# A change to a kernel

A Trainium2 kernel in raw Bass. Each change is traced through the code before it is run; then its result is given, and at the end why.

## The inputs

From the reference program:

~~~python
kernel_name = 'mk_dlrm_tower_d1_rec_r8_01dc1e'
~~~

The reference program's inputs, by name, type and shape:

~~~text
dense_ctx: float32 [1024, 16]
ids: int32 [1024, 32]
tbl_0: float32 [125000, 16]
tbl_1: float32 [1250, 16]
tbl_2: float32 [1000, 16]
tbl_3: float32 [125000, 16]
tbl_4: float32 [125000, 16]
tbl_5: float32 [1250, 16]
tbl_6: float32 [12500, 16]
tbl_7: float32 [1250, 16]
tbl_8: float32 [1000, 16]
tbl_9: float32 [1000, 16]
tbl_10: float32 [1250, 16]
tbl_11: float32 [125000, 16]
tbl_12: float32 [1250, 16]
tbl_13: float32 [12500, 16]
tbl_14: float32 [1250, 16]
tbl_15: float32 [1250, 16]
tbl_16: float32 [1000, 16]
tbl_17: float32 [1000, 16]
tbl_18: float32 [12500, 16]
tbl_19: float32 [125000, 16]
tbl_20: float32 [125000, 16]
tbl_21: float32 [1250, 16]
tbl_22: float32 [125000, 16]
tbl_23: float32 [125000, 16]
tbl_24: float32 [12500, 16]
tbl_25: float32 [125000, 16]
tbl_26: float32 [125000, 16]
tbl_27: float32 [125000, 16]
tbl_28: float32 [12500, 16]
tbl_29: float32 [125000, 16]
tbl_30: float32 [12500, 16]
tbl_31: float32 [1000, 16]
W_top1: float32 [272, 512]
b_top1: float32 [512]
W_top2: float32 [512, 256]
b_top2: float32 [256]
W_top3: float32 [256, 1]
L0_rec_W0: float32 [128, 1024]
L0_rec_b0: float32 [128]
L0_rec_W1: float32 [128, 2048]
L0_rec_b1: float32 [128]
L0_rec_W2: float32 [128, 2048]
L0_rec_b2: float32 [128]
~~~

## The kernel

This version passes the check below. Lines that stand in the diff are not repeated here, as marked.

~~~python
from contextlib import ExitStack
import concourse.bass as bass
from concourse import mybir
ALU = mybir.AluOpType
ACT = mybir.ActivationFunctionType
F32 = mybir.dt.float32
F32R = mybir.dt.float32r
I32 = mybir.dt.int32
U32 = mybir.dt.uint32
P = 128
FIELDS = 32
EMBED = 16
HALF = 64
QUAD = 4
COLS = QUAD * P
TILES_PER_BLOCK = EMBED // QUAD
ITEM = 2
GROUP = 4
CHUNKS = FIELDS * HALF // P
GROUPS = CHUNKS // GROUP
ITEMS = CHUNKS // ITEM
XROWS = FIELDS + FIELDS // 2
DENSE = 16
TOP1, TOP2 = 512, 256
def number(t):
    return TILES_PER_BLOCK * t[0] + t[1]
def after(t, n):
# ... lines 28 to 74 stand in the diff
    BLOCKS = batch // P
# ... lines 76 to 82 stand in the diff
        def ps(name, shape):
# ... lines 84 to 97 stand in the diff
        bias1 = sb("bias1", [P, 1])
        bias_sum = sb("bias_sum", [P, 2])
        neg_bias = sb("neg_bias", [P, 2])
        bias_all = sb("bias_all", [P, 2])
        bt1 = sb("bt1", [P, TOP1 // P])
        bt2 = sb("bt2", [P, TOP2 // P])
# ... lines 104 to 126 stand in the diff
        h0 = [ps(f"h0_{p}", [P, COLS]) for p in range(2)]
        h1 = ps("h1", [P, COLS])
        xT = ps("xT", [P, COLS])
        prep = [bank[:, :].rearrange("p (a b) -> p a b", b=P) for bank in y2]
        s_ids = sem("s_ids")
        s_w0 = sem("s_w0")
        s_w1 = sem("s_w1")
        s_w2 = sem("s_w2")
# ... lines 135 to 164 stand in the diff
        s_sum1 = sem("s_sum1")
        s_sum2 = sem("s_sum2")
        s_fold = sem("s_fold")
        s_z = sem("s_z")
        s_top = sem("s_top")
        s_relu = sem("s_relu")
        s_row = sem("s_row")
        s_out = sem("s_out")
        flat = lambda ap: ap.rearrange("p a b -> p (a b)")
        w1_raw = flat(spread[0][:, 0:4, :])
        w2_raw = flat(spread[0][:, 4:8, :])
# ... lines 176 to 186 stand in the diff
            sp.dma_start(ids_sb[:, :, :], ids.rearrange("(n p) f -> p n f", p=P)).then_inc(s_ids, 16)
            sp.dma_start(w0_raw, w0[:, :]).then_inc(s_w0, 16)
# ... lines 189 to 196 stand in the diff
                sp.dma_start(to, of.rearrange("(p a) -> p a", a=1)).then_inc(s_biases, 16)
            def load_factors(t):
                sp.wait_ge(s_xrows, number(t) + 1)
                sp.dma_start(xcols[number(t)], xrows[:, :]).then_inc(s_xcols, 16)
# ... lines 201 to 207 stand in the diff
                                         [[COLS, FIELDS], [GROUP * COLS, GROUP], [1, COLS]])
                                 ).then_inc(s_shifted, 16)
                sp.dma_start(shifted_tail[:, :], x[FIELDS // 2:XROWS, :]).then_inc(s_shifted, 16)
# ... lines 211 to 236 stand in the diff
                             y_rows[n][0:1, :]).then_inc(s_out, 16)
            sp.wait_ge(s_out, 32)
        @block.gpsimd
        def _(pool):
            pool.memset(ident[:, :], 0.0).then_inc(s_ones, 1)
            pool.wait_ge(s_ones, 1)
            pool.affine_select(out=ident[:, :], in_=ident[:, :], compare_op=ALU.not_equal, fill=1.0,
                               base=0, pattern=[[-1, P]], channel_multiplier=1).then_inc(s_ident, 1)
            pool.wait_ge(s_ids, 16)
            def next_ids(b):
# ... lines 247 to 279 stand in the diff
            with pool.Fori(0, BLOCKS - 2) as i:
                for k in range(START, START + TILES_PER_BLOCK):
                    slot((i, k))
            for k in range(START, 2 * TILES_PER_BLOCK + 1):
                slot((BLOCKS - 2, k))
        @block.tensor
        def _(pe):
            def turn(n, chunks, rows, source):
                if n >= 2:
                    pe.wait_ge(s_stored, n - 1)
                for c in range(chunks):
                    last = pe.transpose(prep[n % 2][0:rows, c, :], source(c), ident[:, :])
                last.then_inc(s_turned, 1)
            pe.wait_ge(s_ident, 1)
            pe.wait_ge(s_sym, 6)
            turn(0, GROUP, P, lambda c: w0_dist[:, P * c:P * (c + 1)])
            turn(1, 1, FIELDS, lambda c: w0_dist[:, P * GROUP:P * GROUP + FIELDS])
            pe.wait_ge(s_w1, 32)
            for g in range(GROUPS):
                turn(2 + g, GROUP, P, lambda c: w1_raw[:, P * (GROUP * g + c):P * (GROUP * g + c + 1)])
# ... lines 300 to 368 stand in the diff
                for k in range(START, START + TILES_PER_BLOCK):
                    slot((i, k))
# ... lines 371 to 378 stand in the diff
                for m in range(TOP1 // P):
                    if step >= len(banks):
                        pe.wait_ge(s_relu, step - len(banks) + 1)
                    bank = banks[step % len(banks)]
                    cols = slice(P * m, P * (m + 1))
                    pe.matmul(bank[:, :], wt1[:, 0, cols], z_kept[:, rows], start=True, stop=False)
                    pe.matmul(bank[:, :], wt1[:, 1, cols], z_last[:, rows], start=False, stop=False)
                    pe.matmul(bank[:, :], wt1_dense[:, cols], denseT[:, rows],
                              start=False, stop=True).then_inc(s_top, 1)
                    step += 1
            for n in range(2):
                pe.wait_ge(s_relu, TOP1 // P * (n + 1))
                for m in range(TOP2 // P):
                    pe.wait_ge(s_relu, step - len(banks) + 1)
                    bank = banks[step % len(banks)]
                    for c in range(TOP1 // P):
                        last = pe.matmul(bank[:, :], wt2[:, c, P * m:P * (m + 1)],
                                         hidden1[:, TOP1 // P * n + c, :], start=(c == 0), stop=(c == TOP1 // P - 1))
                    last.then_inc(s_top, 1)
                    step += 1
            for n in range(2):
                pe.wait_ge(s_relu, 2 * TOP1 // P + TOP2 // P * (n + 1))
                for c in range(TOP2 // P):
                    last = pe.matmul(y2[n][0:1, :], wt3[:, c:c + 1],
                                     hidden2[:, TOP2 // P * n + c, :], start=(c == 0), stop=(c == TOP2 // P - 1))
                last.then_inc(s_top, 1)
        @block.scalar
        def _(act):
            act.wait_ge(s_biases, 5 * 16)
# ... lines 408 to 416 stand in the diff
                act.copy(xrows[:, :], xT[0:XROWS, :]).then_inc(s_xrows, 1)
            def go_on(h, y, half, bias, s_h):
                lanes = slice(half * HALF, half * HALF + HALF)
                for to in (slice(0, HALF), slice(HALF, P)):
# ... lines 421 to 450 stand in the diff
                for k in range(START, START + TILES_PER_BLOCK):
                    slot((i, k))
# ... lines 453 to 459 stand in the diff
                    act.wait_ge(s_top, step + 1)
                    act.activation(hidden1[:, TOP1 // P * n + m, :], banks[step % len(banks)][:, :], ACT.Relu,
                                   bias=bt1[:, m:m + 1]).then_inc(s_relu, 1)
                    step += 1
            for n in range(2):
                for m in range(TOP2 // P):
                    act.wait_ge(s_top, step + 1)
                    act.activation(hidden2[:, TOP2 // P * n + m, :], banks[step % len(banks)][:, :], ACT.Relu,
                                   bias=bt2[:, m:m + 1]).then_inc(s_relu, 1)
                    step += 1
            for n in range(2):
                act.wait_ge(s_top, step + 1)
                act.copy(y_rows[n][0:1, :],
                         y2[n][0:1, :]).then_inc(s_row, 1)
                step += 1
        @block.vector
        def _(dve):
            wide = w0_wide.rearrange("p (f g) -> p f g", g=2 * FIELDS)
            raw = w0_raw.rearrange("p (f g) -> p f g", g=FIELDS)
            dve.wait_ge(s_w0, 16)
            for n in range(2):
                dve.tensor_tensor(wide[:, :, FIELDS * n:FIELDS * (n + 1)], raw, raw.rearrange("p f g -> p g f"),
                                  ALU.add).then_inc(s_sym, 1)
            dve.wait_ge(s_sym, 2)
            def diagonal(ap, width, start, count):
                return bass.AP(ap.tensor, ap.offset + start, [list(ap.ap[0]), [width + 1, count]])
            H = FIELDS // 2
            dve.tensor_copy(w0_dist[:, FIELDS:FIELDS * H].rearrange("p (d f) -> p d f", f=FIELDS),
                            bass.AP(w0_wide.tensor, w0_wide.offset + 1,
                                    [list(w0_wide.ap[0]), [1, H - 1], [2 * FIELDS + 1, FIELDS]])).then_inc(s_sym, 1)
            dve.tensor_copy(w0_dist[:, 0:FIELDS], diagonal(w0_raw, FIELDS, 0, FIELDS)).then_inc(s_sym, 1)
            dve.tensor_copy(w0_dist[:, FIELDS * H:FIELDS * H + H],
# ... lines 492 to 515 stand in the diff
            dve.tensor_scalar(neg_bias[:, :], bias_all[:, :], -1.0, None, ALU.mult).then_inc(s_neg, 1)
            dve.tensor_scalar(bias_sum[:, :], bias_all[:, :], float(EMBED), None, ALU.mult).then_inc(s_neg, 1)
            dve.wait_ge(s_neg, 2)
            dve.wait_ge(s_stored, PREP_GROUPS)
# ... lines 520 to 529 stand in the diff
                    return
                x = shifted if layer == 0 else spread[t[1] % 2]
                b = (xT, h0[t[1] % 2], h1)[layer]
                if layer == 1:
                    if n == 0:
                        dve.wait_ge(s_h0, number(t) + 1)
                    if n % (GROUP // ITEM) == 0:
# ... lines 537 to 553 stand in the diff
                                      ALU.max).then_inc(s_sum, 1)
                else:
                    dve.wait_ge(s_sum, number(t))
# ... lines 557 to 596 stand in the diff
                for k in range(START, START + TILES_PER_BLOCK):
                    slot((i, k))
            for k in range(START, TILES_PER_BLOCK + 1):
                slot((BLOCKS - 1, k))
            sum2((BLOCKS - 1, TILES_PER_BLOCK - 1))
TABLES = FIELDS
def kernel(**inputs):
    import numpy as np
    import concourse.bacc as bacc
    from concourse.bass_utils import run_bass_kernel_spmd
    nc = bacc.Bacc("TRN2", target_bir_lowering=False, num_devices=1)
    arrays = {}
    def dram(name):
        a = np.ascontiguousarray(inputs[name])
        arrays["in_" + name] = a
        return nc.dram_tensor("in_" + name, a.shape, mybir.dt.from_np(a.dtype), kind="ExternalInput").ap()
    batch = inputs["ids"].shape[0]
    tiles = batch // P * TILES_PER_BLOCK
    tables = [dram(f"tbl_{f}") for f in range(TABLES)]
    xcols = nc.dram_tensor("xcols", (tiles, XROWS, COLS), F32, kind="Internal").ap()
    out = nc.dram_tensor("out", (batch, 1), F32, kind="ExternalOutput").ap()
    dlrm_tower(nc, dram("dense_ctx"), dram("ids"), tables, dram("W_top1"), dram("b_top1"),
               dram("W_top2"), dram("b_top2"), dram("W_top3"), dram("L0_rec_W0"), dram("L0_rec_b0"),
               dram("L0_rec_W1"), dram("L0_rec_b1"), dram("L0_rec_W2"), dram("L0_rec_b2"), xcols, out)
    result = run_bass_kernel_spmd(nc, [arrays], core_ids=[0])
    return result.results[0]["out"]
~~~

## The check

Each version is built for the chip and then run in the instruction-level simulator with its race detector on. The run must end, and the outputs must be finite and agree with the reference within bounds. A version can fail by a data race, a semaphore race, a deadlock, NaN or inf, wrong values, a read of memory that it has not written, or a refusal by the build. The simulator fills memory that was never written with NaN and refuses most reads of bytes that still belong to an earlier tile.

## Change 1, to the kernel above

~~~diff
--- before.py
+++ after.py
@@ -28,47 +28,45 @@
     return (t[0], t[1] + n)
 def uses_of_parity(t):
     return TILES_PER_BLOCK // 2 * t[0] + t[1] // 2 + 1
-FIRST1 = 2
-WHERE0 = 3
-SLOT = [(1, j) for j in range(FIRST1)]
-for _j in range(ITEMS):
-    SLOT.append((2, _j))
-    if FIRST1 + _j < ITEMS:
-        SLOT.append((1, FIRST1 + _j))
-    if _j == WHERE0:
-        SLOT += [(0, 0), (0, 1), (0, 2)]
+TAIL = (0, -1)
+SLOT = [(1, 0), (1, 1), (2, 0), (1, 2), (2, 1), (1, 3), TAIL, (0, 0), (2, 2), (1, 4), (0, 1),
+        (2, 3), (1, 5), (2, 4), (1, 6), (2, 5), (1, 7), (2, 6), (2, 7)]
 START = 2
-TAIL = (0, 2)
-WHOLE, SPLIT = 0, 1
-KIND = {0: WHOLE, 1: WHOLE, 2: SPLIT}
-RING = {WHOLE: 5, SPLIT: 4}
-RAW_RING = 2
+WHOLE, BY_POOL, BY_DVE = range(3)
+SPLIT = (BY_POOL, BY_DVE)
+RING = (4, 4, 2)
+RAW_RING = (None, 2, 1)
+LOOKUPS_AFTER = (0, 1, 2, 1, 1, 2, 1)
+def kind_of(item):
+    if item[0] == 1:
+        return WHOLE
+    return BY_DVE if item[0] == 0 or item == (2, 6) else BY_POOL
 def slot_items(n, tiles):
     tile = {0: n + 1, 1: n, 2: n - 1}
     return [x for x in SLOT if 0 <= tile[x[0]] < tiles]
-def kind_items(items, kind):
-    return [x for x in items if KIND[x[0]] == kind and x != TAIL]
+def of_kind(items, kind):
+    return [x for x in items if x != TAIL and kind_of(x) == kind]
 class Plan:
     def __init__(self, tiles):
         self.tiles = tiles
-        self.steady = [len(kind_items(SLOT, kind)) for kind in (WHOLE, SPLIT)]
-        for kind in (WHOLE, SPLIT):
-            assert TILES_PER_BLOCK * self.steady[kind] % RING[kind] == 0
+        self.steady = [len(of_kind(SLOT, kind)) for kind in (WHOLE, *SPLIT)]
+        assert all(TILES_PER_BLOCK * n % ring == 0 for n, ring in zip(self.steady, RING))
+        assert all(TILES_PER_BLOCK * self.steady[kind] % RAW_RING[kind] == 0 for kind in SPLIT)
     def items(self, s):
         return slot_items(number(s), self.tiles) if isinstance(s[0], int) else SLOT
     def before(self, kind, n):
-        return sum(len(kind_items(slot_items(m, self.tiles), kind)) for m in range(-1, n))
+        return sum(len(of_kind(slot_items(m, self.tiles), kind)) for m in range(-1, n))
     def entry(self, s, item):
-        kind = KIND[item[0]]
-        rank = kind_items(self.items(s), kind).index(item)
+        kind = kind_of(item)
+        rank = of_kind(self.items(s), kind).index(item)
         if isinstance(s[0], int):
             return self.before(kind, number(s)) + rank
         return TILES_PER_BLOCK * self.steady[kind] * s[0] + self.before(kind, s[1]) + rank
     def place(self, s, item, ring):
-        kind = KIND[item[0]]
+        kind = kind_of(item)
         if isinstance(s[0], int):
-            return self.entry(s, item) % ring
-        return (self.before(kind, s[1]) + kind_items(SLOT, kind).index(item)) % ring
+            return self.entry(s, item) % ring[kind]
+        return (self.before(kind, s[1]) + of_kind(SLOT, kind).index(item)) % ring[kind]
 def dlrm_tower(nc, dense_ctx, ids, tables, w_top1, b_top1, w_top2, b_top2, w_top3,
                w0, b0, w1, b1, w2, b2, xcols, out):
     batch = ids.shape[0]
@@ -76,7 +74,7 @@
     TILES = BLOCKS * TILES_PER_BLOCK
     assert len(tables) == FIELDS
     plan = Plan(TILES)
-    LAST1, LAST2 = (1, ITEMS - 1), (2, ITEMS - 1)
+    LAST0, LAST1, LAST2 = (0, GROUP // ITEM - 1), (1, ITEMS - 1), (2, ITEMS - 1)
     with ExitStack() as ctx:
         def sb(name, shape, dt=F32):
             return ctx.enter_context(nc.sbuf_tensor(name, shape, dt))
@@ -84,14 +82,12 @@
             return ctx.enter_context(nc.psum_tensor(name, shape, F32))
         def sem(name):
             return ctx.enter_context(nc.semaphore(name))
-        w0T = sb("w0T", [P, GROUP, P])
+        w0T_high = sb("w0T_high", [P, GROUP, P], F32R)
+        w0T_low = sb("w0T_low", [P, GROUP, P], F32R)
         w0T_tail = sb("w0T_tail", [FIELDS, P])
         w1T = sb("w1T", [P, CHUNKS, P])
         w2T_high = sb("w2T_high", [P, CHUNKS, P], F32R)
         w2T_low = sb("w2T_low", [P, CHUNKS, P], F32R)
-        wt1 = sb("wt1", [P, 2, TOP1])
-        wt1_dense = sb("wt1_dense", [DENSE, TOP1])
-        wt2 = sb("wt2", [P, TOP1 // P, TOP2])
         wt3 = sb("wt3", [P, TOP2 // P])
         ident = sb("ident", [P, P])
         bias0 = sb("bias0", [P, 1])
@@ -104,23 +100,24 @@
         ids_sb = sb("ids_sb", [P, BLOCKS, FIELDS], I32)
         ids_now = sb("ids_now", [P, FIELDS], I32)
         looked_up = sb("looked_up", [P, FIELDS, EMBED])
-        emb = sb("emb", [P, EMBED, GROUP, FIELDS])
+        emb = sb("emb", [P, FIELDS, EMBED])
+        four_times = sb("four_times", [P, QUAD, GROUP, FIELDS])
         xrows = sb("xrows", [XROWS, COLS])
         shifted = sb("shifted", [P, GROUP, COLS])
         shifted_tail = sb("shifted_tail", [FIELDS, COLS])
         spread = [sb(f"spread{p}", [P, CHUNKS, COLS]) for p in range(2)]
         prod = [sb(f"prod{r}", [P, ITEM, COLS]) for r in range(RING[WHOLE])]
         prod_tail = sb("prod_tail", [FIELDS, COLS])
-        unsplit = [sb(f"unsplit{r}", [P, ITEM, COLS]) for r in range(RAW_RING)]
-        high = [sb(f"high{r}", [P, ITEM, COLS], F32R) for r in range(RING[SPLIT])]
-        low = [sb(f"low{r}", [P, ITEM, COLS], F32R) for r in range(RING[SPLIT])]
+        unsplit = [None] + [[sb(f"unsplit{kind}{r}", [P, ITEM, COLS]) for r in range(RAW_RING[kind])]
+                            for kind in SPLIT]
+        high = [None] + [[sb(f"high{kind}{r}", [P, ITEM, COLS], F32R) for r in range(RING[kind])]
+                         for kind in SPLIT]
+        low = [None] + [[sb(f"low{kind}{r}", [P, ITEM, COLS], F32R) for r in range(RING[kind])]
+                        for kind in SPLIT]
         acc_kept = sb("acc_kept", [P, COLS])
         acc_last = sb("acc_last", [P, COLS])
-        fold_kept = sb("fold_kept", [P, COLS // 2])
-        fold_last = sb("fold_last", [P, COLS // 2])
         z_kept = sb("z_kept", [P, batch])
         z_last = sb("z_last", [P, batch])
-        denseT = sb("denseT", [DENSE, batch])
         y0 = ps("y0", [P, COLS])
         y1 = ps("y1", [P, COLS])
         y2 = [ps(f"y2_{p}", [P, COLS]) for p in range(2)]
@@ -135,30 +132,31 @@
         s_dense = sem("s_dense")
         s_biases = sem("s_biases")
         s_top_w = sem("s_top_w")
+        s_top_b = sem("s_top_b")
         s_ones = sem("s_ones")
         s_ident = sem("s_ident")
         s_neg = sem("s_neg")
         s_sym = sem("s_sym")
         s_turned = sem("s_turned")
         s_stored = sem("s_stored")
-        s_w2_high = sem("s_w2_high")
+        s_w_high = sem("s_w_high")
+        s_denseT = sem("s_denseT")
         s_now = sem("s_now")
         s_block = sem("s_block")
         s_looked = sem("s_looked")
         s_emb = sem("s_emb")
+        s_four = sem("s_four")
         s_xT = sem("s_xT")
         s_xrows = sem("s_xrows")
         s_xcols = sem("s_xcols")
         s_shifted = sem("s_shifted")
         s_spread = [[sem(f"s_spread{p}{g}") for g in range(GROUPS)] for p in range(2)]
-        s_whole = sem("s_whole")
-        s_whole_used = sem("s_whole_used")
+        s_made = [sem(f"s_made{kind}") for kind in (WHOLE, *SPLIT)]
+        s_high = [None] + [sem(f"s_high{kind}") for kind in SPLIT]
+        s_low = [None] + [sem(f"s_low{kind}") for kind in SPLIT]
+        s_used = [sem(f"s_used{kind}") for kind in (WHOLE, *SPLIT)]
         s_tail = sem("s_tail")
         s_tail_used = sem("s_tail_used")
-        s_raw = sem("s_raw")
-        s_high = sem("s_high")
-        s_low = sem("s_low")
-        s_split_used = sem("s_split_used")
         s_h0 = sem("s_h0")
         s_h1 = sem("s_h1")
         s_sum0 = sem("s_sum0")
@@ -176,11 +174,15 @@
         w0_raw = flat(spread[0][:, 8:10, :])
         w0_wide = flat(spread[0][:, 10:14, :])
         w0_dist = flat(spread[0][:, 14:16, :])
-        dense_raw = shifted[:, 0, 0:BLOCKS * DENSE]
-        hidden1 = spread[0]
+        hidden1 = spread[0][:, 0:8, :]
+        wt1 = spread[0][:, 8:10, :]
+        wt2 = flat(spread[0][:, 10:12, :]).rearrange("p (c n) -> p c n", n=TOP2)
+        wt1_dense = spread[0][0:DENSE, 12, :]
+        denseT = flat(spread[0][0:DENSE, 13:15, :])
+        dense_raw = spread[0][:, 15, 0:BLOCKS * DENSE]
         hidden2 = spread[1]
         y_rows = [acc_kept, acc_last]
-        PREP_GROUPS = 2 + 2 * GROUPS + 2
+        PREP_GROUPS = 2 + 2 * GROUPS
         block = ctx.enter_context(nc.Block())
         @block.sync
         def _(sp):
@@ -189,8 +191,6 @@
             sp.dma_start(w1_raw[0:HALF, :], w1[HALF:P, :]).then_inc(s_w1, 16)
             sp.dma_start(w1_raw[HALF:P, :], w1[0:HALF, :]).then_inc(s_w1, 16)
             sp.dma_start(w2_raw, w2[:, :]).then_inc(s_w2, 16)
-            sp.dma_start(dense_raw.rearrange("p (n c) -> p n c", c=DENSE),
-                         dense_ctx.rearrange("(n p) c -> p n c", p=P)).then_inc(s_dense, 16)
             for to, of in ((bias0[HALF:P, :], b0[HALF:P]), (bias1[0:HALF, :], b1[HALF:P]),
                            (bias_all[0:HALF, 0:1], b0[0:HALF]), (bias_all[HALF:P, 0:1], b1[0:HALF]),
                            (bias_all[:, 1:2], b2)):
@@ -201,7 +201,7 @@
                 sp.wait_ge(s_xcols, 16 * (number(t) + 1))
                 x = xcols[number(t)]
                 if not (isinstance(t[0], int) and number(t) == 0):
-                    sp.wait_ge(s_tail, number(t))
+                    sp.wait_ge(s_made[kind_of(LAST0)], plan.entry(after(t, -2), LAST0) + 1)
                 for j in range(GROUP):
                     sp.dma_start(shifted[FIELDS * j:FIELDS * (j + 1), :, :],
                                  bass.AP(x.tensor, x.offset + j * COLS,
@@ -211,26 +211,30 @@
                 k = t[1]
                 for g in range(GROUPS):
                     if not (isinstance(t[0], int) and number(t) < 2):
-                        sp.wait_ge(s_raw, plan.entry(after(t, -1), (2, GROUP // ITEM * (g + 1) - 1)) + 1)
+                        item = (2, GROUP // ITEM * (g + 1) - 1)
+                        sp.wait_ge(s_made[kind_of(item)], plan.entry(after(t, -1), item) + 1)
                     for half in range(2):
                         sp.dma_start(spread[k % 2][HALF * half:HALF * (half + 1), GROUP * g:GROUP * (g + 1), :],
                                      bass.AP(x.tensor, x.offset + (2 * GROUP * g + half) * COLS,
                                              [[0, HALF], [2 * COLS, GROUP], [1, COLS]])
                                      ).then_inc(s_spread[k % 2][g], 16)
+            sp.dma_start(wt3[:, :], w_top3.rearrange("(c p) n -> p (c n)", p=P), allow_slow_non_contiguous=True).then_inc(s_top_b, 16)
+            sp.dma_start(bt1[:, :], b_top1.rearrange("(c p) -> p c", p=P), allow_slow_non_contiguous=True).then_inc(s_top_b, 16)
+            sp.dma_start(bt2[:, :], b_top2.rearrange("(c p) -> p c", p=P), allow_slow_non_contiguous=True).then_inc(s_top_b, 16)
             sp.wait_ge(s_stored, PREP_GROUPS)
             load_factors((0, 0))
             load_factors((0, 1))
-            sp.dma_start(wt1[:, :, :], w_top1[0:2 * P, :].rearrange("(c p) n -> p c n", p=P)).then_inc(s_top_w, 16)
-            sp.dma_start(wt1_dense[:, :], w_top1[2 * P:2 * P + DENSE, :]).then_inc(s_top_w, 16)
-            sp.dma_start(wt2[:, :, :], w_top2.rearrange("(c p) n -> p c n", p=P)).then_inc(s_top_w, 16)
-            sp.dma_start(wt3[:, :], w_top3.rearrange("(c p) n -> p (c n)", p=P), allow_slow_non_contiguous=True).then_inc(s_top_w, 16)
-            sp.dma_start(bt1[:, :], b_top1.rearrange("(c p) -> p c", p=P), allow_slow_non_contiguous=True).then_inc(s_top_w, 16)
-            sp.dma_start(bt2[:, :], b_top2.rearrange("(c p) -> p c", p=P), allow_slow_non_contiguous=True).then_inc(s_top_w, 16)
             load_factors((0, 2))
             with sp.Fori(0, BLOCKS - 1) as i:
                 for k in range(START, START + TILES_PER_BLOCK):
                     load_factors((i, k + 1))
             load_factors((BLOCKS - 1, START + 1))
+            sp.wait_ge(s_made[kind_of(LAST2)], plan.entry((BLOCKS - 1, TILES_PER_BLOCK - 1), LAST2) + 1)
+            sp.dma_start(dense_raw.rearrange("p (n c) -> p n c", c=DENSE),
+                         dense_ctx.rearrange("(n p) c -> p n c", p=P)).then_inc(s_dense, 16)
+            sp.dma_start(wt1, w_top1[0:2 * P, :].rearrange("(c p) n -> p c n", p=P)).then_inc(s_top_w, 16)
+            sp.dma_start(wt1_dense, w_top1[2 * P:2 * P + DENSE, :]).then_inc(s_top_w, 16)
+            sp.dma_start(wt2, w_top2.rearrange("(c p) n -> p c n", p=P)).then_inc(s_top_w, 16)
             for n in range(2):
                 sp.wait_ge(s_row, n + 1)
                 sp.dma_start(out.rearrange("b a -> a b")[:, TOP1 * n:TOP1 * (n + 1)],
@@ -247,33 +251,41 @@
                 pool.tensor_copy(ids_now[:, :], ids_sb[:, bass.ds(b, 1), :]).then_inc(s_now, 1)
                 pool.wait_ge(s_now, b + 1)
                 pool.sem_inc(s_block, 1)
+            def begin(b):
+                pool.wait_ge(s_looked, 16 * FIELDS * b)
+                pool.wait_ge(s_emb, b)
+                next_ids(b)
             def look_up(f):
                 pool.indirect_dma_start(
                     out=looked_up[:, f, :], out_offset=None, in_=tables[f][:, :],
                     in_offset=bass.IndirectOffsetOnAxis(ap=ids_now[:, f:f + 1].bitcast(U32), axis=0),
                 ).then_inc(s_looked, 16)
             def split_low(s, item):
-                e = plan.entry(s, item)
-                r = plan.place(s, item, RING[SPLIT])
-                pool.wait_ge(s_high, e + 1)
-                pool.tensor_tensor(low[r][:, :, :], unsplit[plan.place(s, item, RAW_RING)][:, :, :],
-                                   high[r][:, :, :].bitcast(F32), ALU.subtract).then_inc(s_low, 1)
+                e, kind = plan.entry(s, item), BY_POOL
+                pool.wait_ge(s_high[kind], e + 1)
+                r = plan.place(s, item, RING)
+                pool.tensor_tensor(low[kind][r][:, :, :], unsplit[kind][plan.place(s, item, RAW_RING)][:, :, :],
+                                   high[kind][r][:, :, :].bitcast(F32), ALU.subtract).then_inc(s_low[kind], 1)
             def slot(s):
-                items = plan.items(s)
-                quarter = (s[1] + 1) % TILES_PER_BLOCK
-                b = s[0] + (s[1] + 1) // TILES_PER_BLOCK + 1
-                look = not isinstance(b, int) or b < BLOCKS
-                if look and quarter == 0:
-                    pool.wait_ge(s_looked, 16 * FIELDS * b)
-                    pool.wait_ge(s_emb, b)
-                    next_ids(b)
-                for n in range(ITEMS):
-                    if (2, n) in items:
-                        split_low(s, (2, n))
-                    if look:
-                        look_up(FIELDS // TILES_PER_BLOCK * quarter + n)
+                quarter = (s[1] + 2) % TILES_PER_BLOCK
+                b = s[0] + (s[1] + 2) // TILES_PER_BLOCK + 1
+                left = list(range(FIELDS // TILES_PER_BLOCK)) if not isinstance(b, int) or b < BLOCKS else []
+                mine = of_kind(plan.items(s), BY_POOL)
+                for n, item in enumerate(mine):
+                    split_low(s, item)
+                    if n == 1 and left and quarter == 0:
+                        begin(b)
+                    if n >= 1:
+                        for _ in range(LOOKUPS_AFTER[n]):
+                            if left:
+                                look_up(FIELDS // TILES_PER_BLOCK * quarter + left.pop(0))
+                for f in left:
+                    look_up(FIELDS // TILES_PER_BLOCK * quarter + f)
             next_ids(0)
             for f in range(FIELDS):
+                look_up(f)
+            begin(1)
+            for f in range(FIELDS // TILES_PER_BLOCK):
                 look_up(f)
             for k in range(-1, START):
                 slot((0, k))
@@ -300,69 +312,79 @@
             pe.wait_ge(s_w2, 16)
             for g in range(GROUPS):
                 turn(2 + GROUPS + g, GROUP, P, lambda c: w2_raw[:, P * (GROUP * g + c):P * (GROUP * g + c + 1)])
-            pe.wait_ge(s_dense, 16)
-            for g in range(2):
-                turn(2 + 2 * GROUPS + g, GROUP, DENSE,
-                     lambda c: dense_raw[:, DENSE * (GROUP * g + c):DENSE * (GROUP * g + c + 1)])
             pe.wait_ge(s_stored, PREP_GROUPS)
             def turn_x(t):
-                q = t[1] % TILES_PER_BLOCK
-                if q == 0:
-                    pe.wait_ge(s_emb, t[0] + t[1] // TILES_PER_BLOCK + 1)
+                pe.wait_ge(s_four, number(t) + 1)
                 if not (isinstance(t[0], int) and number(t) == 0):
                     pe.wait_ge(s_xrows, number(t))
-                    pe.wait_ge(s_tail, number(t))
+                    pe.wait_ge(s_made[kind_of(LAST0)], plan.entry(after(t, -2), LAST0) + 1)
                 for e in range(QUAD):
                     last = pe.transpose(xT[:, P * e:P * (e + 1)],
-                                        emb[:, QUAD * q + e, :, :].rearrange("p a f -> p (a f)"), ident[:, :])
+                                        four_times[:, e, :, :].rearrange("p a f -> p (a f)"), ident[:, :])
                 last.then_inc(s_xT, 1)
+            def accumulator(s, layer):
+                return y2[(s[1] - 1) % 2] if layer == 2 else (y0, y1)[layer]
+            def begin_layer(s, layer):
+                if layer == 0:
+                    pe.wait_ge(s_h0, number(s) + 1)
+                    pe.wait_ge(s_sum0, number(s) + 1)
+                elif layer == 1:
+                    pe.wait_ge(s_h1, number(s))
+                    pe.wait_ge(s_sum1, number(s))
+                elif not isinstance(s[0], int) or number(s) >= 2:
+                    pe.wait_ge(s_sum2, number(s) - 2)
             def multiply(s, item):
                 layer, n = item
-                chunks = range(ITEM * n, ITEM * (n + 1))
+                y = accumulator(s, layer)
                 if item == TAIL:
+                    begin_layer(s, 0)
                     pe.wait_ge(s_tail, number(s) + 2)
-                    pe.matmul(y0[:, :], w0T_tail[:, :], prod_tail[:, :],
-                              start=False, stop=True).then_inc(s_tail_used, 1)
+                    pe.matmul(y[:, :], w0T_tail[:, :], prod_tail[:, :], start=True, stop=False).then_inc(s_tail_used, 1)
                     return
-                if n == 0:
-                    if layer == 0:
-                        pe.wait_ge(s_h0, number(s) + 1)
-                        pe.wait_ge(s_sum0, number(s) + 1)
-                    elif layer == 1:
-                        pe.wait_ge(s_h1, number(s))
-                        pe.wait_ge(s_sum1, number(s))
-                    else:
-                        if not isinstance(s[0], int) or number(s) >= 2:
-                            pe.wait_ge(s_sum2, number(s) - 2)
-                e = plan.entry(s, item)
-                if KIND[layer] == WHOLE:
-                    y, w = (y0, w0T) if layer == 0 else (y1, w1T)
-                    z = prod[plan.place(s, item, RING[WHOLE])]
-                    pe.wait_ge(s_whole, e + 1)
-                    for c in chunks:
-                        last = pe.matmul(y[:, :], w[:, c, :], z[:, c - chunks[0], :], start=(c == 0),
-                                         stop=(item == LAST1 and c == chunks[-1]))
-                    last.then_inc(s_whole_used, 1)
+                if n == 0 and layer > 0:
+                    begin_layer(s, layer)
+                e, kind = plan.entry(s, item), kind_of(item)
+                if kind == WHOLE:
+                    z = prod[plan.place(s, item, RING)]
+                    pe.wait_ge(s_made[kind], e + 1)
+                    for c in range(ITEM):
+                        last = pe.matmul(y[:, :], w1T[:, ITEM * n + c, :], z[:, c, :], start=(n == 0 and c == 0),
+                                         stop=(item == LAST1 and c == ITEM - 1))
+                    last.then_inc(s_used[kind], 1)
                 else:
-                    r = plan.place(s, item, RING[SPLIT])
-                    pe.wait_ge(s_high, e + 1)
-                    for c in chunks:
-                        for w in (w2T_high, w2T_low):
-                            pe.matmul(y2[(s[1] - 1) % 2][:, :], w[:, c, :], high[r][:, c - chunks[0], :],
-                                      start=(c == 0 and w is w2T_high), stop=False)
-                    pe.wait_ge(s_low, e + 1)
-                    for c in chunks:
-                        last = pe.matmul(y2[(s[1] - 1) % 2][:, :], w2T_high[:, c, :], low[r][:, c - chunks[0], :], start=False,
-                                         stop=(item == LAST2 and c == chunks[-1]))
-                    last.then_inc(s_split_used, 1)
+                    z = high[kind][plan.place(s, item, RING)]
+                    pe.wait_ge(s_high[kind], e + 1)
+                    for c in range(ITEM):
+                        for w in ((w0T_high, w0T_low) if layer == 0 else (w2T_high, w2T_low)):
+                            pe.matmul(y[:, :], w[:, ITEM * n + c, :], z[:, c, :],
+                                      start=(layer == 2 and n == 0 and c == 0 and w is w2T_high), stop=False)
+            def multiply_low(s, item):
+                layer, n = item
+                kind = kind_of(item)
+                z = low[kind][plan.place(s, item, RING)]
+                pe.wait_ge(s_low[kind], plan.entry(s, item) + 1)
+                for c in range(ITEM):
+                    last = pe.matmul(accumulator(s, layer)[:, :], (w0T_high if layer == 0 else w2T_high)[:, ITEM * n + c, :],
+                                     z[:, c, :], start=False, stop=(item in (LAST0, LAST2) and c == ITEM - 1))
+                last.then_inc(s_used[kind], 1)
             def slot(s):
                 items = plan.items(s)
-                if (0, 0) in items and (1, 0) not in items:
-                    turn_x(after(s, 1))
+                nxt = after(s, 2)
+                turn_after = (2, 4) if (2, 4) in items else items[-1]
+                waiting = None
                 for item in items:
                     multiply(s, item)
-                    if item == (1, 0) and (0, 0) in items:
-                        turn_x(after(s, 1))
+                    if waiting:
+                        multiply_low(s, waiting)
+                    waiting = item if item != TAIL and kind_of(item) != WHOLE else None
+                    if item == turn_after and (not isinstance(s[0], int) or number(nxt) < TILES):
+                        if waiting and item == items[-1]:
+                            multiply_low(s, waiting)
+                            waiting = None
+                        turn_x(nxt)
+                if waiting:
+                    multiply_low(s, waiting)
+            turn_x((0, 0))
             for k in range(-1, START):
                 slot((0, k))
             with pe.Fori(0, BLOCKS - 1) as i:
@@ -371,8 +393,16 @@
             for k in range(START, TILES_PER_BLOCK + 1):
                 slot((BLOCKS - 1, k))
             banks = [y0, y1, h0[0], h1, xT, h0[1]]
+            pe.wait_ge(s_dense, 16)
+            pe.wait_ge(s_h1, TILES)
+            for b in range(BLOCKS):
+                last = pe.transpose((y0, xT)[b // GROUP][0:DENSE, P * (b % GROUP):P * (b % GROUP + 1)],
+                                    dense_raw[:, DENSE * b:DENSE * (b + 1)], ident[:, :])
+            last.then_inc(s_denseT, 1)
+            pe.wait_ge(s_denseT, 2)
             pe.wait_ge(s_z, 2 * BLOCKS)
-            pe.wait_ge(s_top_w, 6 * 16)
+            pe.wait_ge(s_top_w, 3 * 16)
+            pe.wait_ge(s_top_b, 3 * 16)
             step = 0
             for n in range(2):
                 rows = slice(TOP1 * n, TOP1 * (n + 1))
@@ -408,9 +438,14 @@
             def take_rows(t):
                 b = t[0] + t[1] // TILES_PER_BLOCK
                 act.wait_ge(s_looked, 16 * FIELDS * (b + 1))
+                act.copy(emb[:, :, :], looked_up[:, :, :]).then_inc(s_emb, 1)
+            def repeat_fields(t):
+                q = t[1] % TILES_PER_BLOCK
+                act.wait_ge(s_emb, t[0] + t[1] // TILES_PER_BLOCK + 1)
                 act.wait_ge(s_xT, number(t))
-                act.copy(emb[:, :, :, :], looked_up.rearrange("p f e -> p e f").unsqueeze(2).to_broadcast(
-                    [P, EMBED, GROUP, FIELDS])).then_inc(s_emb, 1)
+                act.copy(four_times[:, :, :, :],
+                         emb[:, :, QUAD * q:QUAD * (q + 1)].rearrange("p f e -> p e f").unsqueeze(2).to_broadcast(
+                             [P, QUAD, GROUP, FIELDS])).then_inc(s_four, 1)
             def take_x(t):
                 act.wait_ge(s_xT, number(t) + 1)
                 act.wait_ge(s_xcols, 16 * number(t))
@@ -421,30 +456,41 @@
                     last = act.activation(h[to, :], y[lanes, :], ACT.Relu, bias=bias[lanes, :])
                 last.then_inc(s_h, 1)
             def split_high(s, item):
-                e = plan.entry(s, item)
-                act.wait_ge(s_raw, e + 1)
-                if not isinstance(e, int) or e >= RING[SPLIT]:
-                    act.wait_ge(s_split_used, e - RING[SPLIT] + 1)
-                act.copy(high[plan.place(s, item, RING[SPLIT])][:, :, :],
-                         unsplit[plan.place(s, item, RAW_RING)][:, :, :]).then_inc(s_high, 1)
+                e, kind = plan.entry(s, item), kind_of(item)
+                act.wait_ge(s_made[kind], e + 1)
+                if not isinstance(e, int) or e >= RING[kind]:
+                    act.wait_ge(s_used[kind], e - RING[kind] + 1)
+                act.copy(high[kind][plan.place(s, item, RING)][:, :, :],
+                         unsplit[kind][plan.place(s, item, RAW_RING)][:, :, :]).then_inc(s_high[kind], 1)
             def slot(s):
                 items = plan.items(s)
-                nxt = after(s, 1)
-                if (0, 0) in items:
+                nxt = after(s, 2)
+                more = not isinstance(s[0], int) or number(nxt) < TILES
+                ready_after = (2, 0) if (2, 0) in items else None
+                if more and not ready_after:
                     if nxt[1] % TILES_PER_BLOCK == 0:
                         take_rows(nxt)
+                    repeat_fields(nxt)
+                for item in items:
+                    if item != TAIL and kind_of(item) != WHOLE:
+                        split_high(s, item)
+                    if more and item == ready_after:
+                        if nxt[1] % TILES_PER_BLOCK == 0:
+                            take_rows(nxt)
+                        repeat_fields(nxt)
+                if LAST0 in items:
+                    act.wait_ge(s_used[kind_of(LAST0)], plan.entry(s, LAST0) + 1)
+                    go_on(h0[(s[1] + 1) % 2], y0, 1, bias0, s_h0)
+                if more:
                     take_x(nxt)
-                for item in items:
-                    if KIND[item[0]] == SPLIT:
-                        split_high(s, item)
-                if (0, 0) in items:
-                    act.wait_ge(s_tail_used, number(nxt) + 1)
-                    go_on(h0[nxt[1] % 2], y0, 1, bias0, s_h0)
-                if (1, 0) in items:
-                    act.wait_ge(s_whole_used, plan.entry(s, LAST1) + 1)
-                    if (2, 0) in items:
-                        act.wait_ge(s_raw, plan.entry(s, LAST2) + 1)
+                if LAST1 in items:
+                    act.wait_ge(s_used[WHOLE], plan.entry(s, LAST1) + 1)
+                    if LAST2 in items:
+                        act.wait_ge(s_made[kind_of(LAST2)], plan.entry(s, LAST2) + 1)
                     go_on(h1, y1, 0, bias1, s_h1)
+            take_rows((0, 0))
+            repeat_fields((0, 0))
+            take_x((0, 0))
             for k in range(-1, START):
                 slot((0, k))
             with act.Fori(0, BLOCKS - 1) as i:
@@ -453,7 +499,10 @@
             for k in range(START, TILES_PER_BLOCK + 1):
                 slot((BLOCKS - 1, k))
             banks = [y0, y1, h0[0], h1, xT, h0[1]]
-            act.wait_ge(s_top_w, 6 * 16)
+            act.wait_ge(s_top_b, 3 * 16)
+            act.wait_ge(s_denseT, 1)
+            act.copy(denseT[:, 0:TOP1], y0[0:DENSE, :])
+            act.copy(denseT[:, TOP1:2 * TOP1], xT[0:DENSE, :]).then_inc(s_denseT, 1)
             step = 0
             for n in range(2):
                 for m in range(TOP1 // P):
@@ -492,24 +541,18 @@
                             diagonal(w0_raw, FIELDS, H, H)).then_inc(s_sym, 1)
             dve.tensor_copy(w0_dist[:, FIELDS * H + H:FIELDS * (H + 1)],
                             diagonal(w0_raw, FIELDS, H * FIELDS, H)).then_inc(s_sym, 1)
-            homes = [w0T[:, :, :], w0T_tail[:, :]]
+            homes = [w0T_high[:, :, :], w0T_tail[:, :]]
             homes += [w1T[:, GROUP * g:GROUP * (g + 1), :] for g in range(GROUPS)]
             homes += [w2T_high[:, GROUP * g:GROUP * (g + 1), :] for g in range(GROUPS)]
-            homes += [denseT[:, TOP1 * g:TOP1 * (g + 1)] for g in range(2)]
+            lows = {0: w0T_low[:, :, :]}
+            lows.update({2 + GROUPS + g: w2T_low[:, GROUP * g:GROUP * (g + 1), :] for g in range(GROUPS)})
             for n, home in enumerate(homes):
                 dve.wait_ge(s_turned, n + 1)
-                if n == 1:
-                    source = prep[1][0:FIELDS, 0, :]
-                elif n >= 2 + 2 * GROUPS:
-                    source = prep[n % 2][0:DENSE, :, :].rearrange("p a b -> p (a b)")
-                else:
-                    source = prep[n % 2][:, :, :]
-                if n in range(2 + GROUPS, 2 + 2 * GROUPS):
-                    g = n - 2 - GROUPS
-                    dve.tensor_copy(home, source).then_inc(s_w2_high, 1)
-                    dve.wait_ge(s_w2_high, g + 1)
-                    dve.tensor_tensor(w2T_low[:, GROUP * g:GROUP * (g + 1), :], source, home.bitcast(F32),
-                                      ALU.subtract).then_inc(s_stored, 1)
+                source = prep[1][0:FIELDS, 0, :] if n == 1 else prep[n % 2]
+                if n in lows:
+                    dve.tensor_copy(home, source).then_inc(s_w_high, 1)
+                    dve.wait_ge(s_w_high, sorted(lows).index(n) + 1)
+                    dve.tensor_tensor(lows[n], source, home.bitcast(F32), ALU.subtract).then_inc(s_stored, 1)
                 else:
                     dve.tensor_copy(home, source).then_inc(s_stored, 1)
             dve.wait_ge(s_biases, 5 * 16)
@@ -520,10 +563,9 @@
             def multiply(s, item):
                 layer, n = item
                 t = after(s, {0: 1, 1: 0, 2: -1}[layer])
-                if item == (0, 0):
+                if item == TAIL:
                     dve.wait_ge(s_shifted, 16 * (GROUP + 1) * (number(t) + 1))
                     dve.wait_ge(s_xT, number(t) + 1)
-                if item == TAIL:
                     dve.wait_ge(s_tail_used, number(t))
                     dve.tensor_tensor(prod_tail[:, :], shifted_tail[:, :], xT[0:FIELDS, :],
                                       ALU.mult).then_inc(s_tail, 1)
@@ -537,17 +579,23 @@
                         dve.wait_ge(s_spread[t[1] % 2][n // (GROUP // ITEM)], 32 * uses_of_parity(t))
                 if item == (2, 0):
                     dve.wait_ge(s_h1, number(t) + 1)
-                e = plan.entry(s, item)
-                if KIND[layer] == WHOLE:
-                    if not isinstance(e, int) or e >= RING[WHOLE]:
-                        dve.wait_ge(s_whole_used, e - RING[WHOLE] + 1)
-                    z, made = prod[plan.place(s, item, RING[WHOLE])], s_whole
+                e, kind = plan.entry(s, item), kind_of(item)
+                if kind == WHOLE:
+                    if not isinstance(e, int) or e >= RING[kind]:
+                        dve.wait_ge(s_used[kind], e - RING[kind] + 1)
+                    z = prod[plan.place(s, item, RING)]
                 else:
-                    if not isinstance(e, int) or e >= RAW_RING:
-                        dve.wait_ge(s_low, e - RAW_RING + 1)
-                    z, made = unsplit[plan.place(s, item, RAW_RING)], s_raw
+                    if not isinstance(e, int) or e >= RAW_RING[kind]:
+                        dve.wait_ge(s_low[kind], e - RAW_RING[kind] + 1)
+                    z = unsplit[kind][plan.place(s, item, RAW_RING)]
                 dve.tensor_tensor(z[:, :, :], x[:, ITEM * n:ITEM * (n + 1), :],
-                                  b[:, :].unsqueeze(1).to_broadcast([P, ITEM, COLS]), ALU.mult).then_inc(made, 1)
+                                  b[:, :].unsqueeze(1).to_broadcast([P, ITEM, COLS]), ALU.mult).then_inc(s_made[kind], 1)
+            def split_low(s, item):
+                e, kind = plan.entry(s, item), BY_DVE
+                dve.wait_ge(s_high[kind], e + 1)
+                r = plan.place(s, item, RING)
+                dve.tensor_tensor(low[kind][r][:, :, :], unsplit[kind][plan.place(s, item, RAW_RING)][:, :, :],
+                                  high[kind][r][:, :, :].bitcast(F32), ALU.subtract).then_inc(s_low[kind], 1)
             def add_up(acc, y, lanes, col, t, s_sum):
                 if t[1] % TILES_PER_BLOCK == 0:
                     dve.tensor_scalar(acc[lanes, :], y[lanes, :], neg_bias[lanes, col:col + 1], None,
@@ -557,40 +605,45 @@
                     dve.scalar_tensor_tensor(out=acc[lanes, :], in0=y[lanes, :],
                                              scalar=neg_bias[lanes, col:col + 1], in1=acc[lanes, :],
                                              op0=ALU.max, op1=ALU.add).then_inc(s_sum, 1)
-            def fold(acc, half, z, col, t, s_sum):
+            def fold(acc, z, col, t, s_sum):
                 b = t[0] + t[1] // TILES_PER_BLOCK
                 dve.wait_ge(s_sum, number(t) + 1)
-                dve.tensor_tensor(half[:, :], acc[:, 0:COLS // 2], acc[:, COLS // 2:COLS],
+                dve.tensor_tensor(acc[:, 0:COLS // 2], acc[:, 0:COLS // 2], acc[:, COLS // 2:COLS],
                                   ALU.add).then_inc(s_fold, 1)
                 dve.wait_ge(s_fold, 2 * b + col + 1)
-                dve.scalar_tensor_tensor(out=z[:, bass.ds(P * b, P)], in0=half[:, 0:P],
-                                         scalar=bias_sum[:, col:col + 1], in1=half[:, P:2 * P],
+                dve.scalar_tensor_tensor(out=z[:, bass.ds(P * b, P)], in0=acc[:, 0:P],
+                                         scalar=bias_sum[:, col:col + 1], in1=acc[:, P:2 * P],
                                          op0=ALU.add, op1=ALU.add).then_inc(s_z, 1)
             KEPT0, KEPT1, ALL = slice(0, HALF), slice(HALF, P), slice(0, P)
             def sum0(t):
-                dve.wait_ge(s_tail_used, number(t) + 1)
+                dve.wait_ge(s_used[kind_of(LAST0)], plan.entry(after(t, -1), LAST0) + 1)
                 add_up(acc_kept, y0, KEPT0, 0, t, s_sum0)
             def sum1(t):
-                dve.wait_ge(s_whole_used, plan.entry(t, LAST1) + 1)
+                dve.wait_ge(s_used[WHOLE], plan.entry(t, LAST1) + 1)
                 add_up(acc_kept, y1, KEPT1, 0, t, s_sum1)
                 if t[1] % TILES_PER_BLOCK == TILES_PER_BLOCK - 1:
                     dve.wait_ge(s_sum0, number(t) + 1)
-                    fold(acc_kept, fold_kept, z_kept, 0, t, s_sum1)
+                    fold(acc_kept, z_kept, 0, t, s_sum1)
             def sum2(t):
-                dve.wait_ge(s_split_used, plan.entry(after(t, 1), LAST2) + 1)
+                dve.wait_ge(s_used[kind_of(LAST2)], plan.entry(after(t, 1), LAST2) + 1)
                 add_up(acc_last, y2[t[1] % 2], ALL, 1, t, s_sum2)
                 if t[1] % TILES_PER_BLOCK == TILES_PER_BLOCK - 1:
-                    fold(acc_last, fold_last, z_last, 1, t, s_sum2)
+                    fold(acc_last, z_last, 1, t, s_sum2)
             def slot(s):
-                items = plan.items(s)
-                for item in items:
+                waiting = None
+                for item in plan.items(s):
                     multiply(s, item)
+                    if waiting:
+                        split_low(s, waiting)
+                    waiting = item if item != TAIL and kind_of(item) == BY_DVE else None
                     if item == (2, 0):
                         sum1(after(s, -1))
-                    if item == (1, 3):
+                    if item == (1, 2):
                         sum0(s)
                     if item == (2, 3) and s[1] >= START:
                         sum2(after(s, -2))
+                if waiting:
+                    split_low(s, waiting)
             for k in range(-1, START):
                 slot((0, k))
             with dve.Fori(0, BLOCKS - 1) as i:
~~~

### Trace

1. Hunks in order.
   - The plan gets a new `SLOT`, kinds WHOLE/BY_POOL/BY_DVE, `RING = (4, 4, 2)` and `RAW_RING = (None, 2, 1)`.
   - Buffers: `w0T_high/low`, a smaller `emb`, `four_times`, and per-kind `unsplit`, `high`, `low`. The top weights and `denseT` move into `spread[0]`, and the fold halves go.
   - Semaphores become `s_made`, `s_high`, `s_low`, `s_used` per kind, plus `s_four`, `s_denseT`, `s_top_b`, `s_w_high`.
   - SP: waits on `s_made`; late loads of dense and top weights.
   - Pool: `begin(b)`, with lookups one quarter earlier.
   - PE: `turn_x` two tiles ahead, TAIL first with `start=True`, `multiply_low` delayed by one item, and the dense transposes at the end.
   - ACT: `repeat_fields`, a new order, and `denseT` copies.
   - DVE: `homes`/`lows`, its own `split_low`, in-place `fold`, moved sums.

2. Constants: TILES_PER_BLOCK = 16/4 = 4, CHUNKS = 16, GROUPS = 4, ITEMS = 8. BLOCKS is 8, since hidden rows use two halves of 512, so TILES = 32. Full slots hold 8 WHOLE, 7 BY_POOL and 3 BY_DVE items: (0,0), (0,1), (2,6). The asserts give 32%4, 28%4, 12%2, 28%2 and 12%1, all 0.

3. Does the symbolic `entry` agree with real counts? BY_DVE counts for slots -1, 0, 1, 2 are 2, 2, 3, 3. For (i,1) with i=1 the formula gives 12+4 = 16, and the real sum over slots -1..4 is 2+2+3+3+3+3 = 16. The lowest symbolic index used is (i,1), in `load_factors`, `sum0`, `sum1` and `sum2`. The counts agree.

4. SBUF bytes per partition:
   - Weights: 4096 + 512 + 3·8192 + 8 = 29192. `ident` 512, ids 1152, small biases 56: 30912.
   - `looked_up`, `emb`, `four_times`, `xrows`: 8192, giving 39104. `shifted` and its tail: 10240, giving 49344.
   - `spread` 65536, giving 114880. `prod` 16384 and its tail 2048: 133312.
   - `unsplit` 3·4096 = 12288: 145600. `high` and `low`, 12·4096 = 49152: 194752.
   - acc 4096 and z 8192: 207040.

   The Trainium skill's page on SBUF gives about 208 KiB = 212992 usable. It fits, about 5.8 KiB below. PSUM: `y0`, `y1`, two `y2`, two `h0`, `h1`, `xT` are eight banks.

5. Preparation: DVE homes n=0..9 and PREP_GROUPS = 10 match. `s_w_high` waits are 1 for n=0 and 2..5 for n=6..9. `turn(n)` waits `s_stored >= n - 1` before reusing `prep[n % 2]`. `turn_x((0, 0))` needs `s_four >= 1`. ACT supplies it after `take_rows` (lookups at 512) and `repeat_fields` (`s_xT >= 0`). `take_x((0, 0))` then gives `s_xrows = 1`, and SP stores `xcols[0]` and fills `shifted`: 5 DMAs, 80 on `s_shifted`. The first slot's inputs therefore arrive.

6. Pool lookups: the prologue issues block 0, `begin(1)`, and 8 lookups of block 1. Slots -1, 0, 1 do quarters 1, 2, 3. Slot 2 does `begin(2)` after the second split, waiting `s_emb >= 2`. ACT's `take_rows` of block 1 in slot 2 follows (2,0), so it is reachable. `LOOKUPS_AFTER` sums to 8.

7. First DVE slot, s = (0,-1), number -1. `slot_items(-1)` uses tile = {0: 0, 1: -1, 2: -2}, so items = [TAIL, (0,0), (0,1)]. Both layer-0 items are BY_DVE. Does a raw ring of one survive neighbours with nothing between them? The loop is:
   `multiply(s, item)`, then `if waiting: split_low(s, waiting)`, then `waiting = item ...`.
   - TAIL: waits `s_shifted >= 80`, `s_xT >= 1`, `s_tail_used >= 0`; writes `prod_tail`; waiting = None.
   - (0,0): e = before(BY_DVE,-1) + 0 = 0, since `range(-1, -1)` is empty. `e >= RAW_RING[kind]` is 0 >= 1, false, so no wait. It writes `unsplit[2][0]` and `s_made2` = 1. waiting = (0,0).
   - (0,1): `multiply` comes first. e = 1 and 1 >= 1 holds, so `dve.wait_ge(s_low[kind], e - RAW_RING[kind] + 1)` is `s_low2 >= 1`.

8. Who increments `s_low2` to 1? Pool's `split_low` fixes `kind = BY_POOL` and touches only `s_low1`. The other incrementer is DVE's `split_low`, which for (0,0) is issued after `multiply(s, (0, 1))` on the same DVE stream. The wait therefore stands in front of its sole producer. Could an earlier increment help? Slot -1 is the first one (`for k in range(-1, START)`), and nothing before it increments `s_low2`.

9. Does the steady slot hide this? In `SLOT`, (0,0) is followed by (2,2), after whose product `split_low` of (0,0) runs; then (1,4), then (0,1). The count is met there. In slot 0, (0,0) is followed by (1,4), also safe. (2,6) is followed by (2,7), a Pool item, so that pair is safe too. The adjacency (0,0),(0,1) arises in slot -1, where layers 1 and 2 have no tile.

10. Consequences elsewhere in slot -1: ACT copies high for (0,0), then waits `s_made2 >= 2`. PE multiplies TAIL and (0,0) high, then waits `s_high2 >= 2` for (0,1). SP's `load_factors((0,1))` waits `s_xrows >= 2`, which ACT's later `take_x` would give. No engine can advance `s_low2`.

11. Remaining places, briefly. `dense_raw` and the top weights land in `spread[0]` after (2,7) of slot 31, whose layer-2 tile is 30, even parity, the last reader. PE's dense transposes into `y0` and `xT` wait `s_h1 >= 32`. That follows DVE's made (1,7) of slot 31, issued after `sum0` there. In-place `fold` of block 0 occurs in `sum1` after (2,0), before `sum0` of the next block's first tile after (1,2). `s_denseT` goes 1 by PE, then 2 by ACT. No fault is found in these.

12. Weighing: the spaces and shapes stand, and no earlier race or unwritten read was found. The self-wait in the first slot is unconditional and independent of timing. The forecast is a deadlock, with DVE stopped on `s_low2 >= 1` in slot -1.

Verdict before the run: it deadlocks (chance of passing: 3 in 100).

### Result

The version deadlocked.

~~~text
DeadlockException: Deadlock detected!
simulate(): machine quiescent with 29 timeline(s) still parked — deadlock:
  core 0 I-1087: parked on SemWait { wait: SyncWait { sync_type: semaphore, id: 137, ant_name: Some("s_high2"), wait_mode: sem_ge_imm, wait_value: Some(2), wait_reg: None }, receive_overhead_ns: 29 }
  core 0 I-2273: parked on SemWait { wait: SyncWait { sync_type: semaphore, id: 135, ant_name: Some("s_made2"), wait_mode: sem_ge_imm, wait_value: Some(2), wait_reg: None }, receive_overhead_ns: 8 }
[cut]
~~~

## Trying a fix

Steps 7 and 8 found this fault. The printed waits, `s_high2` >= 2 and `s_made2` >= 2, belong to PE and ACT as step 10 describes. Both need the product of (0,1), which DVE holds behind its own `s_low2` >= 1. The pending split must precede that product.

~~~diff
--- before.py
+++ after.py
@@ -633,4 +633,7 @@
                 waiting = None
                 for item in plan.items(s):
+                    if waiting and item != TAIL and kind_of(item) == BY_DVE:
+                        split_low(s, waiting)
+                        waiting = None
                     multiply(s, item)
                     if waiting:
~~~

In slot -1 DVE now splits (0,0) once ACT raises `s_high2` to 1, which needs only `s_made2` >= 1. Then `s_low2` is 1 and (0,1) may reuse the single raw buffer. Other slots have no neighbouring BY_DVE items, so their order stays. No count or buffer changes. The remaining risk is a race or wrong value that the early stop hid, most likely in the moved dense part. Chance of passing: 85 in 100.

The patched version failed with a data race.

~~~text
RaceCondition: Single-core race (core 0)
WRITE(acc_kept) without proper synchronization with prior op READ(acc_kept) which is DVE instruction #122, but this WRITE is only synchronized with DVE instructions through #121.
Prior Instruction I-3177 : DVE TensorScalarPtr out=[dt.float32@z_kept_set:R[DVE_tmp_3175][[1024, 128], [1, 128]]] in=[dt.float32@acc_kept_set:[[512, 128], [1, 128]], dt.float32@bias_sum_set:[[2, 128], [1, 1]], dt.float32@acc_kept_set+128:[[512, 128], [1, 128]]] op0=AluOpType.add reverse0=False op1=AluOpType.add reverse1=False apply_transpose=False is_tensor_scalar_addr=False is_scalar_tensor_tensor=True is_tensor_tensor_scan=False negate_second_output=False  update:S[s_z]++1
[cut]
~~~

### A second try, on top of the first

The first fault is gone: the run now passes slot -1 and reaches `fold`, where a second fault that it hid shows. The message names a read of `acc_kept` as DVE instruction #122, raising `s_z`, and a later write covered only through #121. The change dropped the fold halves, so the second instruction of `fold` reads `acc` itself. Its wait on `s_fold` covers only the add before it. In slot 4b+4, `sum1` folds block b, and `sum0` then starts the next block by overwriting `acc_kept` with no wait on `s_z`. `acc_last` has the same gap. Folds alternate kept, last, so the count after one is 2b + col + 1. A wait for it at the end of `fold` covers both accumulators and every later write, and avoids the -1 that a wait in `add_up` would ask for in block 0.

~~~diff
--- before.py
+++ after.py
@@ -615,4 +615,5 @@
                                          scalar=bias_sum[:, col:col + 1], in1=acc[:, P:2 * P],
                                          op0=ALU.add, op1=ALU.add).then_inc(s_z, 1)
+                dve.wait_ge(s_z, 2 * b + col + 1)
             KEPT0, KEPT1, ALL = slice(0, HALF), slice(HALF, P), slice(0, P)
             def sum0(t):
~~~

Only DVE raises `s_z`, once per fold, in the order kept then last of each block. The new wait follows its own producer, so it cannot block, and the increments after it are ordered behind it. It ends at 16, the count that PE awaits. No space changes. The loop's later blocks and the moved dense and top part may not have run before the race stopped the check, so a further hidden fault there is the main risk. Chance of passing: 82 in 100.

The patched version passed the check.

The pass confirms both patches together; neither the `s_z` wait alone nor a chip run was tested. The faults are cured, with more order than needed. "`acc_last` has the same gap" is false: before its next overwrite, `sum2` already waits for PE's use of a (2,7) product that DVE made after that fold. For `acc_kept`, a wait before `sum0`'s overwrite would do; at the end of `fold` it also holds back the products that follow.

## Why change 1 failed

The first rule comes from the code: an in-order stream cannot pass a wait whose increment it issues later. Before the change every low split ran on Pool, a different stream from the DVE products that wait for it. The Trainium skill calls VectorE's queue strict FIFO, so a chip would hang too (not run there).

The second rule comes from the check: issue order on DVE does not order a write behind an earlier read there; a wait or an explicit drain has to cover the read's completion. Before the change `fold` read `acc` only in its first add, which its own wait on `s_fold` covered, and the last read was of `fold_kept` or `fold_last`. Folding in place moved that last read onto the accumulator, and nothing between it and the `sum0` of the next block covered it.

The trace in hindsight. Steps 7 and 8 decided the first fault, and step 10 foresaw both parked waits. Recounted: 207040 bytes, 16 entries before (1,1), 8 lookups, `s_w_high` 1 to 5. The first try's run shows what the deadlock had hidden: step 11's finding of no fault in the in-place `fold` does not hold. The order it gives, the fold in `sum1` after (2,0) and `sum0` after (1,2), is right, but it is only the order of issue. It named no wait for the last read of `acc_kept` to finish. The patched version adds one at the end of `fold`.

To carry over. When a product is software-pipelined one item ahead of the operation that frees its ring slot, and the ring has depth 1, check the filtered first and last slots, where items of the same ring may become neighbours. When a scratch buffer is dropped for work in place, find the wait that covers the last read before the next overwrite.
